# A change to a kernel

A Trainium2 kernel in raw Bass. Each change is traced through the code before it is run; then its result is given, and at the end why.

## The inputs

From the reference program:

~~~python
kernel_name = 'mk_adaln_ffn_d1_seqx_r4_cf9f3c'
_drawn_inputs = setup_inputs
def setup_inputs(seed: int=0):
    np.random.seed(seed)
    _w = jnp.asarray
    def _rec_inputs():
        import jax
        import jax.numpy as jnp
        _rk = jax.random.key(seed)
        x = -0.000125 + 0.9999 * jax.random.normal(jax.random.fold_in(_rk, 1), (128, 64, 256), jnp.float32)
        _lenS = 64 - jax.random.randint(jax.random.fold_in(_rk, 7), (128,), 0, max(1, 64 // 4) + 1, jnp.int32)
        _lenS2 = 64 - jax.random.randint(jax.random.fold_in(_rk, 8), (128,), 0, max(1, 64 // 4) + 1, jnp.int32)
        cond_1024 = 0.00513981 + 1.0024 * jax.random.normal(jax.random.fold_in(_rk, 11), (128, 256), jnp.float32)
        return (x, cond_1024)
    x, cond_1024 = _rec_inputs()
    def _L0_cond_setup():
        import jax, jax.numpy as jnp
        import numpy as np
        IN_FEATURES = 256
        OUT_FEATURES = 256
        BATCH = 32
        SEQ = 256
        EPS = 1e-08
        key = jax.random.key(seed)
        k1, k2, k3 = jax.random.split(key, 3)
        Efou = jax.random.normal(k1, (BATCH, SEQ, IN_FEATURES), dtype=jnp.float32)
        y = jax.random.normal(k2, (BATCH, IN_FEATURES), dtype=jnp.float32)
        weight = jax.random.normal(k3, (IN_FEATURES, OUT_FEATURES), dtype=jnp.float32)
        return {'Efou': Efou, 'y': y, 'weight': weight}
    _L0_cond_all = _L0_cond_setup()
    _L0_cond_in = {k: v for k, v in _L0_cond_all.items() if k in ('weight',)}
    del _L0_cond_all
    def _L0_ffn_setup():
        import jax, jax.numpy as jnp
        import numpy as np
        TOP_K = 2
        CAP_FACTOR = 1.25
        def _gelu(x):
            return 0.5 * x * (1.0 + jnp.tanh(jnp.sqrt(2.0 / jnp.pi) * (x + 0.044715 * x ** 3)))
        key = jax.random.key(seed)
        ks = jax.random.split(key, 6)
        B, S, D, F, E = (4, 512, 256, 1024, 8)
        return {'hidden_states': jax.random.normal(ks[0], (B, S, D), dtype=jnp.float32), 'wr': jax.random.normal(ks[1], (E, D), dtype=jnp.float32) * 0.02, 'w1': jax.random.normal(ks[2], (E, D, F), dtype=jnp.float32) * 0.02, 'b1': jnp.zeros((E, F), dtype=jnp.float32), 'w2': jax.random.normal(ks[3], (E, F, D), dtype=jnp.float32) * 0.02, 'b2': jnp.zeros((E, D), dtype=jnp.float32)}
    _L0_ffn_all = _L0_ffn_setup()
    _L0_ffn_in = {k: v for k, v in _L0_ffn_all.items() if k in ('wr', 'w1', 'b1', 'w2', 'b2')}
    del _L0_ffn_all
    return {'x': x, 'cond_1024': cond_1024, 'L0_cond_weight': _L0_cond_in['weight'], 'L0_ffn_wr': _L0_ffn_in['wr'], 'L0_ffn_w1': _L0_ffn_in['w1'], 'L0_ffn_b1': _L0_ffn_in['b1'], 'L0_ffn_w2': _L0_ffn_in['w2'], 'L0_ffn_b2': _L0_ffn_in['b2']}
def setup_inputs(seed=0):
    import zlib
    import numpy as np
    out = dict(_drawn_inputs(seed))
    spreads = {'L0_ffn_b1': (0.0, 0.305), 'L0_ffn_b2': (0.0, 0.1)}
    factors = {}
    for name, (base, spread) in spreads.items():
        noise = np.random.default_rng([zlib.crc32(name.encode()), seed]).standard_normal(out[name].shape)
        drawn = base * np.exp(spread * noise) if base else spread * noise
        out[name] = jnp.asarray(drawn.astype(out[name].dtype))
    for name, factor in factors.items():
        out[name] = (out[name] * factor).astype(out[name].dtype)
    return out
~~~

## The kernel

This version passes the check below. Parts that the changes do not touch are left out, as marked.

~~~python
from contextlib import ExitStack
import numpy as np
import concourse.bass as bass
from concourse import mybir
F32 = mybir.dt.float32
F32R = mybir.dt.float32r
BF16 = mybir.dt.bfloat16
F16 = mybir.dt.float16
I32 = mybir.dt.int32
ALU = mybir.AluOpType
ACT = mybir.ActivationFunctionType
AX_X = mybir.AxisListType.X
P = 128
B, S, D = 128, 64, 256
E, F, TOP_K = 8, 1024, 2
T = B * S
CAP = max(8, int(max(1, T * TOP_K // E) * 1.25))
KC = D // P
FC = F // P
EPS = 1e-8
TILES = 4
ROWS = TILES * P
GROUPS = T // ROWS
GB = ROWS // S
JOINED = 4
SETS = GROUPS // JOINED
TS = JOINED * TILES
X_RING = 4
ROW_RING = 2
HOT_RING = 3
M_RING = 3
GATE_AT = P
UPPER_AT = P + E
# ... lines 34 to 45 stand in the diff
LAG = 2
MAGIC = float(3 << 22)
# ... lines 48 to 58 stand in the diff
assert COLS * P < NO_SLOT and MID <= 1 << 11 and SETS % 2 == 0
def build(nc, x, x_t, cond_t, w, wr_t, w1, b1_t, w2, b2, ident, tri, expert_low, slot_base, middle_ids, lanes,
          early_consts, plan_consts, slot_consts, out):
    hidden = nc.dram_tensor("hidden", [T + PAD, ROW], F32, kind="Internal").ap()
    x_cols = x_t.rearrange("(k p) (g n) -> g p k n", p=P, n=ROWS)
# ... lines 64 to 67 left out
    with ExitStack() as ctx:
        def sb(name, shape, dt=F32):
            return ctx.enter_context(nc.sbuf_tensor("sb_" + name, shape, dt))
        def sem(name):
            return ctx.enter_context(nc.semaphore(name))
        bank = [ctx.enter_context(nc.psum_tensor(f"bank{i}", [P, 512], F32)) for i in range(8)]
# ... lines 74 to 81 left out
        lane_sb = sb("lanes", [P, COLS, TILES], F16)
        w_sb = sb("w", [P, KC, D])
        wsq_sb = sb("wsq", [P, KC, D])
        b1_sb = sb("b1", [P, E * FC])
        b2_sb = sb("b2", [P, E * D])
# ... lines 87 to 97 stand in the diff
        plan_f = sb("plan_f", [P, E + 1])
        valid = sb("valid", [P, E, TILES_E])
        upper = sb("upper", [P, E, TILES_E])
        lower_list = sb("lower_list", [P, COLS])
        ids = sb("ids", [P, EARLY_TILES + COLS], I32)
        short = sb("short", [P, EARLY_TILES])
# ... lines 104 to 109 stand in the diff
        root_t = sb("root_t", [P, KC * B])
        tmp_t = sb("tmp_t", [P, KC * B])
        d_t = sb("d_t", [P, KC, B])
        x_in = [sb(f"x{i}", [P, KC, ROWS]) for i in range(X_RING)]
        hid_t = [sb(f"hid_t{i}", [P, KC, ROWS]) for i in range(2)]
        rows = [sb(f"rows{i}", [P, TS, ROW]) for i in range(ROW_RING)]
        RE = [P, TS, E]
        rest = sb("rest", RE)
# ... lines 118 to 122 left out
        before = sb("before", [P, E], BF16)
        slot_e = sb("slot_e", RE)
        over = sb("over", RE)
# ... lines 126 to 138 left out
        xg = sb("xg", [P, SUBS, ROW])
        gates = sb("gates", [P, 2 * SUBS * E])
        gather_ids = sb("gather_ids", [P, SUBS], I32)
        add_ids = sb("add_ids", [P, SUBS], I32)
        ids_ring = sb("ids_ring", [P, 4 * SUBS], I32)
# ... lines 144 to 146 left out
        h_raw_sb = sb("h_raw", [P, RING * SLOTS])
        h_raw = [h_raw_sb[:, i * SLOTS:(i + 1) * SLOTS] for i in range(RING)]
        h_hi = [sb(f"h_hi{i}", [P, SLOTS], F32R) for i in range(RING)]
        h_lo = [sb(f"h_lo{i}", [P, SLOTS], F32R) for i in range(RING)]
# ... lines 151 to 157 left out
        LAST_SET = GROUPS - JOINED
        def lane_hot(g):
# ... lines 160 to 162 left out
            at = (g - LAST_SET) % 2 * (TOP_K * P * TILES)
# ... lines 164 to 175 left out
        pad_zero = sem("pad_zero")
# ... lines 177 to 212 left out
        plan_step = sem("plan_step")
        plan_ready = sem("plan_ready")
# ... lines 215 to 218 left out
        gather_listed = sem("gather_listed")
# ... lines 220 to 229 left out
        h_ready = sem("h_ready")
        y_done = sem("y_done")
        y_read = sem("y_read")
        y_ready = sem("y_ready")
        added = sem("added")
# ... lines 235 to 245 left out
        COUNT_AT = TS * E
        HALF_AT = COUNT_AT + E
        THIRD_AT = HALF_AT + E
# ... lines 249 to 262 stand in the diff
            def load_x(g):
                sp.dma_start(x_in[g % X_RING][:, :, :], x_cols[g, :, :, :]).then_inc(x_loaded[g % X_RING], 16)
            def copy_x(g):
                sp.dma_start(out_copy[g, :, :], x_copy[g, :, :]).then_inc(out_written, 16)
            def load_weights(e):
                sp.dma_start(w_raw[:, 0:WCOLS].rearrange("p (k f) -> p k f", k=KC),
                             w1_rows[e, :, :, :]).then_inc(w_loaded, 16)
                sp.dma_start(w_raw[:, WCOLS:2 * WCOLS].rearrange("p (c d) -> p c d", c=FC),
                             w2_rows[e, :, :, :]).then_inc(w_loaded, 16)
            load_x(0)
            sp.dma_start(w_sb[:, :, :], w.rearrange("(k p) o -> p k o", p=P)).then_inc(w_in, 16)
            for g in range(1, X_RING):
# ... lines 275 to 281 stand in the diff
            def store_rows(s):
                sp.wait_ge(rows_ready, s + 1)
                sp.dma_start(hidden[PAD + s * TS * P:PAD + (s + 1) * TS * P, :].rearrange("(j p) c -> p j c", p=P),
                             rows[s % ROW_RING][:, :, :]).then_inc(rows_stored[s % ROW_RING], 16)
            for g in range(X_RING, GROUPS):
# ... lines 287 to 303 left out
            sp.wait_ge(w_lo_done, PIECES)
            load_weights(1)
            with sp.Fori(0, E - 2) as e:
                sp.wait_ge(w_lo_done, PIECES * (e + 2))
                load_weights(e + 2)
            sp.wait_ge(plan_ready, 1)
            n_all = all_blocks(sp)
            sp.wait_ge(added, n_all * (16 * SUBS))
# ... lines 312 to 353 stand in the diff
            gather(2)
            next_block(1, SUBS, 2)
            pool.wait_ge(out_written, out_filled)
            pool.wait_ge(early_ready, 2)
            pool.wait_ge(rows_stored[0], 32)
            next_block(2, 2 * SUBS, 3)
            adds(0)
# ... lines 361 to 380 stand in the diff
            for _ in range(WARM):
                pe.matmul(bank[6][:, 0:P], ones_sb[:, :], ones_sb[:, :], start=True, stop=True)
            pe.wait_ge(set_dve, 4)
            for o in range(KC):
                for k in range(KC):
                    last = pe.matmul(bank[7][:, o * B:(o + 1) * B], wsq_sb[:, k, o * P:(o + 1) * P],
                                     ysq_t[:, k, :], start=(k == 0), stop=(k == KC - 1))
            last.then_inc(set_pe, 1)
            def modulate(g):
# ... lines 390 to 394 left out
                for o in range(KC):
# ... lines 396 to 398 left out
                    for k in range(KC):
                        mm = pe.matmul(m_bank[c % M_RING][:, :], w_sb[:, k, o * P:(o + 1) * P],
                                       x_in[g % X_RING][:, k, :], start=(k == 0), stop=(k == KC - 1))
                    mm.then_inc(m_done, 1)
# ... lines 403 to 415 left out
            def positions(s):
# ... lines 417 to 429 left out
                pe.matmul(pos_bank[:, 0:TS * E].rearrange("p (j e) -> p j e", e=E), ones_sb[:, :],
                          before[:, :].unsqueeze(1).to_broadcast(RE), start=False, stop=True).then_inc(pos_done, 1)
            def list_slots(g):
# ... lines 433 to 439 left out
                for c in range(TOP_K):
                    for j in range(TILES):
                        mm = pe.matmul(list_part[part], lane_hot(g)[:, c, :, j],
# ... lines 443 to 445 left out
                mm.then_inc(listed, 1)
            pe.wait_ge(w_in, 16)
            modulate(0)
            for g in range(1, GROUPS):
# ... lines 450 to 461 left out
                if g == 3 * JOINED:
                    pe.wait_ge(counted, 2)
                    pe.matmul(pos_bank[:, HALF_AT:HALF_AT + E], ones_sb[:, :], before[:, :],
                              start=True, stop=True).then_inc(half_counted, 1)
                if g == GROUPS - 1:
# ... lines 467 to 533 stand in the diff
            transpose_block()
            turn_back(GROUPS - 1)
            list_slots(LAST_SET - 2)
            list_slots(LAST_SET - 1)
            pe.wait_ge(w_lo_done, PIECES)
            pe.wait_ge(xt_ready, KC)
            pe.wait_ge(row_copied, GROUPS * TILES)
# ... lines 541 to 565 stand in the diff
            for at in (0, P + 2 * E):
                act.dma_start(back_sb[:, at:at + P], ident).then_inc(const_in, 16)
# ... lines 568 to 574 left out
            def scale_x(g):
                act.wait_ge(x_loaded[g % X_RING], 16 * (g // X_RING + 1))
                for i in range(GB):
                    cols = x_in[g % X_RING][:, 0, i * S:(i + 1) * S]
                    b = g * GB + i
                    ins = act.mul(cols, cols, ys_t[:, 0, b:b + 1])
                ins.then_inc(xs_lower, 1)
# ... lines 582 to 584 left out
            def split_piece(u, i, n_loaded):
                if i == 0:
                    act.wait_ge(w_loaded, n_loaded)
                cols = slice(i * PIECE, (i + 1) * PIECE)
                act.copy(w_hi[u][:, cols], w_raw[:, cols]).then_inc(w_hi_done, 1)
# ... lines 590 to 601 left out
            def scale_hidden(g):
# ... lines 603 to 605 left out
                for i in range(GB):
                    cols = slice(i * S, (i + 1) * S)
                    b = g * GB + i
                    ins = act.mul(hid_t[g % 2][:, 0, cols], m_bank[KC * g % M_RING][:, cols], d_t[:, 0, b:b + 1])
                ins.then_inc(hid_lower, 1)
            def split_rows(b):
                act.wait_ge(t_done, b + 1)
                for k in range(KC):
                    act.copy(xt_hi[:, k * SLOTS:(k + 1) * SLOTS], x_bank[k][:, 0:SLOTS]).then_inc(xt_hi_done, 1)
            act.wait_ge(set_dve, 10)
            scale_hidden(0)
            for g in range(GROUPS):
# ... lines 618 to 623 left out
                if g == GROUPS - 1:
                    split_rows(0)
                copy_back(g)
                if 2 <= g < 2 + PIECES:
                    split_piece(0, g - 2, 32)
# ... lines 629 to 643 stand in the diff
                    if piece0 is not None and f in SPLIT_AT:
                        split_piece(1 - u, piece0 + SPLIT_AT.index(f), 32 * (e + 2))
# ... lines 646 to 673 stand in the diff
                return tile[:, k, g * GB:(g + 1) * GB].unsqueeze(2).to_broadcast([P, GB, S])
            dve.memset(empty_sb[:, 0:1], 0.0).then_inc(zeros, 1)
# ... lines 676 to 683 left out
            dve.tensor_scalar(ys_flat, ys_flat, scale, None, ALU.mult).then_inc(set_dve, 1)
            dve.wait_ge(set_dve, 2)
            dve.tensor_tensor(ysq_flat, ys_flat, ys_flat, ALU.mult).then_inc(set_dve, 1)
            dve.wait_ge(w_in, 16)
            dve.tensor_tensor(wsq_sb[:, :, :], w_sb[:, :, :], w_sb[:, :, :], ALU.mult).then_inc(set_dve, 1)
            def scale_x(g):
                dve.wait_ge(x_loaded[g % X_RING], 16 * (g // X_RING + 1))
                cols = x_in[g % X_RING][:, 1, :].rearrange("p (b s) -> p b s", s=S)
                dve.tensor_tensor(cols, cols, by_batch(ys_t, 1, g), ALU.mult).then_inc(xs_upper, 1)
            scale_x(0)
            cols0 = x_in[0][:, 0, :].rearrange("p (b s) -> p b s", s=S)
            dve.tensor_tensor(cols0, cols0, by_batch(ys_t, 0, 0), ALU.mult).then_inc(xs_first, 1)
            dve.wait_ge(set_pe, 1)
            dve.tensor_scalar(var_t[:, :], bank[7][:, 0:KC * B], EPS, None, ALU.add).then_inc(set_dve, 1)
# ... lines 698 to 701 left out
            dve.tensor_tensor(tmp_t[:, :], root_t[:, :], root_t[:, :], ALU.mult).then_inc(set_dve, 1)
            dve.wait_ge(set_dve, 7)
            dve.tensor_tensor(tmp_t[:, :], tmp_t[:, :], var_t[:, :], ALU.mult).then_inc(set_dve, 1)
            dve.wait_ge(set_dve, 8)
            dve.tensor_scalar(tmp_t[:, :], tmp_t[:, :], -0.5, 1.5, ALU.mult, ALU.add).then_inc(set_dve, 1)
            dve.wait_ge(set_dve, 9)
            dve.tensor_tensor(d_flat, tmp_t[:, :], root_t[:, :], ALU.mult).then_inc(set_dve, 1)
# ... lines 709 to 711 left out
            def split_piece(u, i, count):
                cols = slice(i * PIECE, (i + 1) * PIECE)
# ... lines 714 to 720 left out
            def whole(make, *args):
                with nc.allow_low_precision(reason="whole numbers below 2**24"):
                    return make(*args)
# ... lines 724 to 791 left out
            def one_hot(hot, n, of, g):
                at = g % JOINED * TILES
# ... lines 794 to 832 left out
            def list_third_block():
# ... lines 834 to 844 left out
                whole(dve.tensor_tensor, ids[:, more], early_ids[:, more], spare[:, more], ALU.min).then_inc(early_ready, 1)
                blocks = short[:, :].rearrange("p (k s) -> p s k", s=SUBS)[:, 0, :]
                dve.tensor_reduce(missing[:, :], blocks, AX_X, ALU.add).then_inc(early_step, 1)
# ... lines 848 to 867 left out
            totals = pos_bank[:, COUNT_AT:COUNT_AT + E]
            def base_of_slots():
# ... lines 870 to 873 left out
                dve.scalar_tensor_tensor(upper[:, :, :], upper[:, :, :], float(HALF), over_experts(2), ALU.mult,
                                         ALU.add).then_inc(base_step, 1)
                dve.wait_ge(base_step, 2)
                dve.tensor_tensor(upper[:, :, :], upper[:, :, :], valid[:, :, :], ALU.mult).then_inc(base_step, 1)
                dve.wait_ge(base_step, 3)
                dve.tensor_tensor(upper[:, :, :], upper[:, :, :], lower_list[:, :].rearrange("p (e t) -> p e t", e=E),
                                  ALU.add).then_inc(base_step, 1)
            def plan_blocks():
                dve.wait_ge(base_step, 4)
# ... lines 883 to 913 stand in the diff
                    dve.wait_ge(xt_hi_done, b * KC + (k + 1))
                    dve.tensor_tensor(xt_lo[:, rows_k], x_bank[k][:, 0:SLOTS], xt_hi[:, rows_k].bitcast(F32),
                                      ALU.subtract).then_inc(xt_ready, 1)
            def take_gates(b, first=False):
                if not first:
                    dve.wait_ge(y_ready, b * SUBS - SUBS)
# ... lines 920 to 929 stand in the diff
            choose(SETS - 1)
            set_gates(SETS - 1)
            split_chunk(0, 0)
# ... lines 933 to 950 stand in the diff
                        base_of_slots()
                    if f == 6 and not last:
                        split_rows(b + 1)
                        take_gates(b + 1, first=isinstance(b, int) and b == 0)
                    if piece0 is not None and f in SPLIT_AT:
                        i = piece0 + SPLIT_AT.index(f)
                        split_piece(1 - u, i, PIECES * (e + 1) + (i + 1))
                if isinstance(b, int) and b == 1:
                    plan_blocks()
                if not last:
# ... lines 961 to 998 stand in the diff
    return {
        "ident": np.eye(P, dtype=np.float32),
        "tri": (p[:, None] <= p[None, :]).astype(np.float32),
        "expert_low": np.tile(np.arange(E, dtype=np.float32) - E, (P, 1)),
        "slot_base": np.tile(np.arange(E, dtype=np.float32) * (TILES_E * P) - 1, (P, 1)),
# ... lines 1004 to 1010 stand in the diff
    import concourse.bacc as bacc
    from concourse.bass_utils import run_bass_kernel_spmd
# ... lines 1013 to 1026 left out
    args = [nc.dram_tensor(k, v.shape, mybir.dt.from_np(v.dtype), kind="ExternalInput").ap()
            for k, v in arrays.items()]
    out = nc.dram_tensor("out_rows", (T + PAD, D), F32, kind="ExternalOutput").ap()
# ... lines 1030 to 1032 left out
~~~

## The check

Each version is built for the chip and then run in the instruction-level simulator with its race detector on. The run must end, and the outputs must be finite and agree with the reference within bounds. A version can fail by a data race, a semaphore race, a deadlock, NaN or inf, wrong values, a read of memory that it has not written, or a refusal by the build. The simulator fills memory that was never written with NaN and refuses most reads of bytes that still belong to an earlier tile.

## Change 1, to the kernel above

~~~diff
--- before.py
+++ after.py
@@ -34,12 +34,17 @@
 ROW = 2 * P + E
 SUBS = 3
 SLOTS = SUBS * P
-BLOCKS = -(-CAP // SLOTS)
-LEAST = 4
+SHORT = 2
+FEW_ROWS = 16
+LEAST = 5
+LONG_LEAST = 3
+BLOCKS_FOR = {13: (3, 2), 14: (3, 3), 15: (3, 3), 16: (4, 2), 17: (3, 4), 18: (4, 3), 19: (5, 2), 20: (4, 4)}
 EARLY = 3
 EARLY_TILES = EARLY * SUBS
 FIRST_LEAST = EARLY + 2
-TILES_E = BLOCKS * SUBS
+assert FIRST_LEAST == LEAST
+FULL = CAP // P
+TILES_E = -(-FULL // SUBS) * SUBS
 COLS = E * TILES_E
 HALF = T // 2
 MID = HALF // 2
@@ -48,11 +53,11 @@
 RING = 4
 H_BANKS = 2
 OPEN = 2
-assert ROWS == 512 and T % (4 * ROWS) == 0 and BLOCKS < 16 and LEAST * SLOTS <= CAP and 3 * COLS <= 512
+assert ROWS == 512 and T % (4 * ROWS) == 0 and CAP % P == 0 and max(BLOCKS_FOR) == FULL and 3 * COLS <= 512
 WCOLS = KC * F
 PIECE = 512
 PIECES = 2 * WCOLS // PIECE
-PAD = SUBS * P
+PAD = (SUBS + 1) * P
 NO_SLOT = float(1 << 16)
 WARM = 44
 BIG = 3.0e38
@@ -87,11 +92,14 @@
         warm_sb = sb("warm", [P, 1])
         b1_now = [sb(f"b1_now{u}", [P, FC]) for u in range(2)]
         empty_sb = sb("empty", [P, ROW])
-        plan_sb = sb("plan_consts", [P, BLOCKS + (E + 1) * E + E])
+        plan_sb = sb("plan_consts", [P, FULL + (E + 1) * E + 2 * E * FULL])
         early_sb = sb("early_consts", [P, 2 * EARLY_TILES])
         slot_sb = sb("slot_consts", [P, 3, TILES_E])
-        steps_e = sb("steps_e", [P, E, BLOCKS])
-        count_e = sb("count_e", [P, E + 1])
+        steps_e = sb("steps_e", [P, E, FULL])
+        more_e = sb("more_e", [P, 2, E, FULL])
+        count_e = sb("count_e", [P, 2, E])
+        blocks_e = sb("blocks_e", [P, E])
+        field_e = sb("field_e", [P, E + 1])
         sums_e = sb("sums_e", [P, E + 1, E])
         before_e = sb("before_e", [P, E + 1])
         plan = sb("plan", [P, 2 * (E + 1) + 1], I32)
@@ -104,6 +112,7 @@
         spare = sb("spare", [P, EARLY_TILES])
         early_ids = sb("early_ids", [P, EARLY_TILES])
         missing = sb("missing", [P, 1])
+        spare_row = sb("spare_row", [P, 1], I32)
         ys_t = sb("ys_t", [P, KC, B])
         ysq_t = sb("ysq_t", [P, KC, B])
         var_t = sb("var_t", [P, KC * B])
@@ -249,14 +258,14 @@
         x_bank = [bank[0], bank[1]]
         y_bank = [bank[2][:, 0:D], bank[2][:, 256:256 + D], bank[6][:, 0:D]]
         h_bank = [bank[4], bank[5]]
-        out_filled = 16 * (SUBS + GROUPS)
+        out_filled = 16 * (PAD // P + GROUPS)
         def plan_of(eng, e):
-            both = eng.value_load(plan[0:1, bass.ds(e, 1)], min_val=0)
-            before = both // 16
-            return before, before + both % 16 + LEAST
+            all_three = eng.value_load(plan[0:1, bass.ds(e, 1)], min_val=0)
+            before = all_three // 256
+            return before, before + all_three % 16 + LONG_LEAST, before + all_three // 16 % 16 + LEAST
         def all_blocks(eng, less=0):
             at = less * (E + 1) + E
-            return eng.value_load(plan[0:1, at:at + 1], min_val=16 * (E * LEAST - less * LAG)) // 16
+            return eng.value_load(plan[0:1, at:at + 1], min_val=256 * (E * LEAST - less * LAG)) // 256
         block = ctx.enter_context(nc.Block())
         @block.sync
         def _(sp):
@@ -275,7 +284,7 @@
                 load_x(g)
             sp.wait_ge(zeros, 1)
             sp.wait_ge(set_dve, 1)
-            for s in range(SUBS):
+            for s in range(PAD // P):
                 sp.dma_start(hidden[s * P:(s + 1) * P, :], empty_sb[:, :]).then_inc(pad_zero, 16)
                 sp.dma_start(out[s * P:(s + 1) * P, :], empty_sb[:, 0:D]).then_inc(out_written, 16)
             load_weights(0)
@@ -312,42 +321,47 @@
             sp.sem_inc(sp_paced)
         @block.gpsimd
         def _(pool):
-            def list_block(k, tile):
-                block_ids = ids[:, bass.ds(tile, SUBS)]
-                pool.tensor_copy(gather_ids[:, :], block_ids)
-                pool.tensor_copy(ids_ring[:, bass.ds((k % 4) * SUBS, SUBS)], block_ids).then_inc(gather_listed, 1)
-            def gather(sets=SETS):
+            def list_block(k, tile, subs=SUBS):
+                block_ids = ids[:, bass.ds(tile, subs)]
+                pool.tensor_copy(gather_ids[:, 0:subs], block_ids)
+                if subs < SUBS:
+                    pool.tensor_copy(gather_ids[:, subs:], spare_row[:, :])
+                    pool.tensor_copy(ids_ring[:, bass.ds((k % 4) * SUBS + subs, 1)], spare_row[:, :])
+                pool.tensor_copy(ids_ring[:, bass.ds((k % 4) * SUBS, subs)], block_ids).then_inc(gather_listed, 1)
+            def gather(sets=SETS, subs=SUBS):
                 for s in range(SUBS):
+                    n = P if s < subs else FEW_ROWS
                     pool.indirect_dma_start(
-                        xg[:, s, :], None, hidden[0:PAD + sets * TS * P, :],
-                        bass.IndirectOffsetOnAxis(gather_ids[:, s:s + 1], axis=0),
+                        xg[0:n, s, :], None, hidden[0:PAD + sets * TS * P, :],
+                        bass.IndirectOffsetOnAxis(gather_ids[0:n, s:s + 1], axis=0),
                     ).then_inc(gathered, 16)
-            def adds(b):
+            def adds(b, subs=SUBS):
                 pool.tensor_copy(add_ids[:, :], ids_ring[:, bass.ds((b % 4) * SUBS, SUBS)]).then_inc(add_listed, 1)
                 pool.wait_ge(add_listed, b + 1)
                 pool.sem_inc(pool_paced)
                 for s in range(SUBS):
                     pool.wait_ge(y_ready, b * SUBS + (s + 1))
                     pool.sem_inc(pool_paced)
+                    n = P if s < subs else FEW_ROWS
                     pool.indirect_dma_start(
-                        out, bass.IndirectOffsetOnAxis(add_ids[:, s:s + 1], axis=0),
-                        y[s][:, :], None, compute_op=ALU.add,
+                        out, bass.IndirectOffsetOnAxis(add_ids[0:n, s:s + 1], axis=0),
+                        y[s][0:n, :], None, compute_op=ALU.add,
                     ).then_inc(added, 16)
                 pool.wait_ge(added, b * (16 * SUBS) + 16 * SUBS)
                 pool.sem_inc(y_free, SUBS)
-            def next_block(k, tile, sets=SETS):
+            def next_block(k, tile, sets=SETS, subs=SUBS):
                 pool.wait_ge(t_done, k)
                 pool.sem_inc(pool_paced)
                 pool.wait_ge(meta_done, k)
                 pool.sem_inc(pool_paced)
-                list_block(k, tile)
+                list_block(k, tile, subs)
                 pool.wait_ge(gather_listed, k + 1)
                 pool.sem_inc(pool_paced)
-                gather(sets)
+                gather(sets, subs)
             pool.sem_inc(y_free, 1)
             pool.wait_ge(early_ready, 1)
             list_block(0, 0)
-            pool.wait_ge(pad_zero, 16 * SUBS)
+            pool.wait_ge(pad_zero, 16 * (PAD // P))
             pool.wait_ge(rows_stored[0], 16)
             pool.wait_ge(rows_stored[1], 16)
             pool.wait_ge(gather_listed, 1)
@@ -361,20 +375,24 @@
             pool.wait_ge(ids_ready, 1)
             pool.wait_ge(plan_ready, 1)
             pool.wait_ge(rows_stored[1], 32)
-            _, end = plan_of(pool, 0)
+            _, _, end = plan_of(pool, 0)
             filled = pool.value_load(plan[0:1, 2 * (E + 1):2 * (E + 1) + 1], min_val=0, max_val=EARLY)
             with pool.Fori(1, end - LAG) as b:
                 next_block(b + LAG, (b - 1 + filled) * SUBS + EARLY_TILES)
                 adds(b)
             with pool.Fori(1, E) as e:
-                both = pool.value_load(plan[0:1, bass.ds(e + (E + 1), 1)], min_val=0)
-                start = both // 16
-                with pool.Fori(start, start + both % 16 + LEAST) as b:
-                    next_block(b + LAG, e * TILES_E + (b - start) * SUBS + EARLY_TILES)
+                start, short_at, end = plan_of(pool, e + (E + 1))
+                tile = e * TILES_E + EARLY_TILES
+                with pool.Fori(start, short_at) as b:
+                    next_block(b + LAG, tile + (b - start) * SUBS)
+                    adds(b)
+                tile = tile + (short_at - start) * SUBS
+                with pool.Fori(short_at, end) as b:
+                    next_block(b + LAG, tile + (b - short_at) * SHORT, subs=SHORT)
                     adds(b)
             rest = all_blocks(pool, less=1)
             for i in range(LAG):
-                adds(rest + i)
+                adds(rest + i, SHORT)
         @block.tensor
         def _(pe):
             pe.wait_ge(ones_set, 1)
@@ -467,67 +485,67 @@
                     pe.wait_ge(counted, 3)
                     pe.matmul(pos_bank[:, THIRD_AT:THIRD_AT + E], ones_sb[:, :], before[:, :],
                               start=True, stop=True)
-            def transpose_block():
+            def transpose_block(subs=SUBS):
                 for k in range(KC):
-                    for s in range(SUBS):
+                    for s in range(subs):
                         mm = pe.transpose(x_bank[k][:, s * P:(s + 1) * P],
                                           xg[:, s, k * UPPER_AT:k * UPPER_AT + P], ident_sb)
                 mm.then_inc(t_done, 1)
-            def first_product(u, f):
-                h = h_bank[f % H_BANKS][:, 0:SLOTS]
+            def first_product(u, f, subs=SUBS):
+                h = h_bank[f % H_BANKS][:, 0:subs * P]
                 for k in range(KC):
                     cols = slice(k * F + f * P, k * F + (f + 1) * P)
-                    rows = slice(k * SLOTS, (k + 1) * SLOTS)
+                    rows = slice(k * SLOTS, k * SLOTS + subs * P)
                     pe.matmul(h, w_hi[u][:, cols], xt_hi[:, rows], start=(k == 0), stop=False)
                     pe.matmul(h, w_hi[u][:, cols], xt_lo[:, rows], start=False, stop=False)
                     mm = pe.matmul(h, w_lo[u][:, cols], xt_hi[:, rows], start=False, stop=(k == KC - 1))
                 mm.then_inc(h_open, 1)
-            def second_product(u, f):
+            def second_product(u, f, subs=SUBS):
                 cols = slice(WCOLS + f * D, WCOLS + (f + 1) * D)
-                for s in range(SUBS):
+                for s in range(subs):
                     hi = h_hi[f % RING][:, s * P:(s + 1) * P]
                     lo = h_lo[f % RING][:, s * P:(s + 1) * P]
                     y = y_bank[s]
                     pe.matmul(y, hi, w_hi[u][:, cols], start=(f == 0 and s != 1), stop=False, skip_group_check=True)
                     pe.matmul(y, hi, w_lo[u][:, cols], start=False, stop=False, skip_group_check=True)
                     mm = pe.matmul(y, lo, w_hi[u][:, cols], start=False, stop=(f == FC - 1), skip_group_check=True)
-                    if f == FC - 1:
-                        mm.then_inc(y_done, 1)
+                    if f == FC - 1 and s > 0:
+                        mm.then_inc(y_done, SUBS - subs + 1)
             def bank_read(b, f):
                 pe.wait_ge(gelu_done, b * FC + (f + 1))
             def chunk_split(b, f):
                 pe.wait_ge(h_ready, b * FC + (f + 1))
             TURN = 3
-            def one_block(u, u_next, b, weights=None):
+            def one_block(u, u_next, b, weights=None, subs=SUBS, subs_next=SUBS):
                 bank_read(b, 0)
-                first_product(u, 2)
+                first_product(u, 2, subs)
                 for f in range(3, FC):
                     bank_read(b, f - 2)
-                    first_product(u, f)
+                    first_product(u, f, subs)
                     if f == 3:
                         pe.wait_ge(y_read, b * SUBS + SUBS)
                     if f - 3 == TURN and u_next is not None:
                         pe.wait_ge(gathered, b * (16 * SUBS) + 32 * SUBS)
-                        transpose_block()
+                        transpose_block(subs_next)
                     chunk_split(b, f - 3)
-                    second_product(u, f - 3)
+                    second_product(u, f - 3, subs)
                     if isinstance(b, int) and b < 2 and f % 2 == 1 and f >= 5:
                         list_slots(LAST_SET + 2 * b + (f - 5) // 2)
                 chunk_split(b, FC - 3)
-                second_product(u, FC - 3)
+                second_product(u, FC - 3, subs)
                 if u_next is not None:
                     if weights is not None:
                         pe.wait_ge(w_lo_done, weights)
                     pe.wait_ge(xt_ready, b * KC + 2 * KC)
                     bank_read(b, FC - 2)
-                    first_product(u_next, 0)
+                    first_product(u_next, 0, subs_next)
                 chunk_split(b, FC - 2)
-                second_product(u, FC - 2)
+                second_product(u, FC - 2, subs)
                 if u_next is not None:
                     bank_read(b, FC - 1)
-                    first_product(u_next, 1)
+                    first_product(u_next, 1, subs_next)
                 chunk_split(b, FC - 1)
-                second_product(u, FC - 1)
+                second_product(u, FC - 1, subs)
             pe.wait_ge(gathered, 16 * SUBS)
             pe.wait_ge(hid_lower, GROUPS)
             pe.wait_ge(hid_upper, GROUPS)
@@ -541,25 +559,30 @@
             for f in range(OPEN):
                 first_product(0, f)
             positions(SETS - 1)
-            def expert(u, e, start, end):
-                with pe.Fori(start, end - 1) as b:
+            def expert(u, e, start, short_at, end):
+                with pe.Fori(start, short_at - 1) as b:
                     one_block(u, u, b)
+                one_block(u, u, short_at - 1, subs_next=SHORT)
+                with pe.Fori(short_at, end - 1) as b:
+                    one_block(u, u, b, subs=SHORT, subs_next=SHORT)
                 if e is None:
-                    one_block(u, None, end - 1)
+                    one_block(u, None, end - 1, subs=SHORT)
                 else:
-                    one_block(u, 1 - u, end - 1, PIECES * (e + 2))
+                    one_block(u, 1 - u, end - 1, PIECES * (e + 2), subs=SHORT)
             for b in range(EARLY):
                 one_block(0, 0, b)
             pe.wait_ge(plan_ready, 1)
-            _, end = plan_of(pe, 0)
-            expert(0, 0, EARLY, end)
+            _, _, end = plan_of(pe, 0)
+            with pe.Fori(EARLY, end - 1) as b:
+                one_block(0, 0, b)
+            one_block(0, 1, end - 1, PIECES * 2)
             with pe.Fori(0, E // 2 - 1) as pair:
                 for u in (1, 0):
                     e = pair * 2 + (2 - u)
-                    start, end = plan_of(pe, e)
-                    expert(u, e, start, end)
-            start, end = plan_of(pe, E - 1)
-            expert(1, None, start, end)
+                    start, short_at, end = plan_of(pe, e)
+                    expert(u, e, start, short_at, end)
+            start, short_at, end = plan_of(pe, E - 1)
+            expert(1, None, start, short_at, end)
         @block.scalar
         def _(act):
             act.dma_start(ys_t[:, :, :], cond_t.rearrange("(k p) b -> p k b", p=P)).then_inc(cond_in, 16)
@@ -629,15 +652,15 @@
             odds(SETS - 1)
             act.wait_ge(late_in, 16 * LATE)
             act.activation(warm_sb[:, :], empty_sb[:, 0:1], ACT.Gelu_apprx_tanh)
-            def gelu(u, b, f):
+            def gelu(u, b, f, subs=SUBS):
                 act.wait_ge(h_open, b * FC + (f + 1))
-                for h in (h_raw[f % RING], h_hi[f % RING][:, :]):
-                    ins = act.activation(h, h_bank[f % H_BANKS][:, 0:SLOTS], ACT.Gelu_apprx_tanh,
+                for h in (h_raw[f % RING], h_hi[f % RING]):
+                    ins = act.activation(h[:, 0:subs * P], h_bank[f % H_BANKS][:, 0:subs * P], ACT.Gelu_apprx_tanh,
                                          bias=b1_now[u][:, f:f + 1])
                 ins.then_inc(gelu_done, 1)
-            def one_block(u, e, b, piece0, last=False):
+            def one_block(u, e, b, piece0, last=False, subs=SUBS):
                 for f in range(FC):
-                    gelu(u, b, f)
+                    gelu(u, b, f, subs)
                     if f == 6 and not last:
                         act.wait_ge(h_open, b * FC + FC)
                         split_rows(b + 1)
@@ -646,28 +669,33 @@
             def bias(u, e):
                 act.copy(b1_now[u][:, :], b1_sb[:, bass.ds(e * FC, FC)]).then_inc(bias_now, 1)
                 act.wait_ge(bias_now, e + 1)
-            def expert(u, e, start, end):
+            def expert(u, e, start, short_at, end):
                 for j in range(2):
                     one_block(u, e, start + j, j * len(SPLIT_AT))
-                with act.Fori(start + 2, end) as b:
+                with act.Fori(start + 2, short_at) as b:
                     one_block(u, e, b, None)
+                if short_at is not end:
+                    with act.Fori(short_at, end) as b:
+                        one_block(u, e, b, None, subs=SHORT)
             bias(0, 0)
             for b in range(EARLY - 1):
                 one_block(0, 0, b, None)
             act.wait_ge(plan_ready, 1)
-            _, end = plan_of(act, 0)
-            expert(0, 0, EARLY - 1, end)
+            _, _, end = plan_of(act, 0)
+            expert(0, 0, EARLY - 1, end, end)
             with act.Fori(0, E // 2 - 1) as pair:
                 for u in (1, 0):
                     e = pair * 2 + (2 - u)
                     bias(u, e)
-                    start, end = plan_of(act, e)
-                    expert(u, e, start, end)
+                    start, short_at, end = plan_of(act, e)
+                    expert(u, e, start, short_at, end)
             bias(1, E - 1)
-            start, end = plan_of(act, E - 1)
-            with act.Fori(start, end - 1) as b:
+            start, short_at, end = plan_of(act, E - 1)
+            with act.Fori(start, short_at) as b:
                 one_block(1, E - 1, b, None)
-            one_block(1, E - 1, end - 1, None, last=True)
+            with act.Fori(short_at, end - 1) as b:
+                one_block(1, E - 1, b, None, subs=SHORT)
+            one_block(1, E - 1, end - 1, None, last=True, subs=SHORT)
         @block.vector
         def _(dve):
             def by_batch(tile, k, g):
@@ -883,31 +911,42 @@
                 dve.wait_ge(listed, GROUPS)
                 whole(dve.tensor_tensor, ids[:, EARLY_TILES:], list_part[2], upper[:, :, :].rearrange("p e t -> p (e t)"),
                       ALU.add).then_inc(ids_ready, 1)
-                dve.tensor_tensor(steps_e[:, :, :], totals.unsqueeze(2).to_broadcast([P, E, BLOCKS]),
-                                  plan_sb[:, 0:BLOCKS].unsqueeze(1).to_broadcast([P, E, BLOCKS]),
-                                  ALU.is_gt).then_inc(plan_step, 1)
+                EF = [P, E, FULL]
+                earlier = plan_sb[:, FULL:FULL + (E + 1) * E].rearrange("p (a e) -> p a e", e=E)
+                adding = plan_sb[:, FULL + (E + 1) * E:].rearrange("p (v e t) -> p v e t", v=2, e=E)
+                dve.tensor_tensor(steps_e[:, :, :], totals.unsqueeze(2).to_broadcast(EF),
+                                  plan_sb[:, 0:FULL].unsqueeze(1).to_broadcast(EF), ALU.is_gt).then_inc(plan_step, 1)
                 dve.wait_ge(plan_step, 1)
-                dve.tensor_reduce(count_e[:, 0:E], steps_e[:, :, :], AX_X, ALU.add)
-                dve.memset(count_e[:, E:E + 1], 0.0).then_inc(plan_step, 1)
+                dve.tensor_tensor(more_e[:, :, :, :], adding, steps_e[:, :, :].unsqueeze(1).to_broadcast([P, 2, E, FULL]),
+                                  ALU.mult).then_inc(plan_step, 1)
                 dve.wait_ge(plan_step, 2)
+                dve.memset(field_e[:, E:E + 1], 0.0)
+                dve.tensor_reduce(count_e[:, :, :], more_e[:, :, :, :], AX_X, ALU.add).then_inc(plan_step, 1)
+                dve.wait_ge(plan_step, 3)
                 dve.wait_ge(early_step, 6)
-                dve.tensor_tensor(count_e[:, 0:1], count_e[:, 0:1], missing[:, :], ALU.add).then_inc(plan_step, 1)
                 whole(dve.tensor_scalar, plan[:, 2 * (E + 1):], missing[:, :], -1.0, float(EARLY), ALU.mult, ALU.add)
-                dve.wait_ge(plan_step, 3)
-                dve.tensor_tensor(count_e[:, 0:E], count_e[:, 0:E], plan_sb[:, BLOCKS + (E + 1) * E:], ALU.max).then_inc(plan_step, 1)
+                whole(dve.tensor_scalar, spare_row[:, :], slot_sb[:, 1, SUBS - 1:SUBS], float(P), None, ALU.add)
+                dve.tensor_tensor(count_e[:, :, 0:1], count_e[:, :, 0:1], missing[:, :].unsqueeze(1).to_broadcast([P, 2, 1]),
+                                  ALU.add).then_inc(plan_step, 1)
                 dve.wait_ge(plan_step, 4)
-                dve.tensor_tensor(sums_e[:, :, :], count_e[:, 0:E].unsqueeze(1).to_broadcast([P, E + 1, E]),
-                                  plan_sb[:, BLOCKS:BLOCKS + (E + 1) * E].rearrange("p (a e) -> p a e", e=E),
+                dve.tensor_scalar(count_e[:, 0, 0:1], count_e[:, 0, 0:1], -float(LEAST), 0.0, ALU.add, ALU.max)
+                dve.tensor_scalar(count_e[:, 1, 0:1], count_e[:, 1, 0:1], -float(LONG_LEAST), float(LEAST - LONG_LEAST),
+                                  ALU.add, ALU.max).then_inc(plan_step, 1)
+                dve.wait_ge(plan_step, 5)
+                dve.tensor_scalar(blocks_e[:, :], count_e[:, 0, :], float(LEAST), None, ALU.add)
+                dve.scalar_tensor_tensor(field_e[:, 0:E], count_e[:, 0, :], 16.0, count_e[:, 1, :],
+                                         ALU.mult, ALU.add).then_inc(plan_step, 1)
+                dve.wait_ge(plan_step, 6)
+                dve.tensor_tensor(sums_e[:, :, :], blocks_e[:, :].unsqueeze(1).to_broadcast([P, E + 1, E]), earlier,
                                   ALU.mult).then_inc(plan_step, 1)
-                dve.wait_ge(plan_step, 5)
+                dve.wait_ge(plan_step, 7)
                 dve.tensor_reduce(before_e[:, :], sums_e[:, :, :], AX_X, ALU.add).then_inc(plan_step, 1)
-                dve.tensor_scalar(count_e[:, 0:E], count_e[:, 0:E], -float(LEAST), None, ALU.add).then_inc(plan_step, 1)
-                dve.wait_ge(plan_step, 7)
-                whole(dve.scalar_tensor_tensor, plan[:, 0:E + 1], before_e[:, :], 16.0, count_e[:, :], ALU.mult, ALU.add)
-                dve.scalar_tensor_tensor(plan_f[:, :], before_e[:, :], 16.0, count_e[:, :],
+                dve.wait_ge(plan_step, 8)
+                whole(dve.scalar_tensor_tensor, plan[:, 0:E + 1], before_e[:, :], 256.0, field_e[:, :], ALU.mult, ALU.add)
+                dve.scalar_tensor_tensor(plan_f[:, :], before_e[:, :], 256.0, field_e[:, :],
                                          ALU.mult, ALU.add).then_inc(plan_step, 1)
-                dve.wait_ge(plan_step, 8)
-                whole(dve.tensor_scalar, plan[:, E + 1:2 * (E + 1)], plan_f[:, :], -16.0 * LAG, None, ALU.add).then_inc(plan_ready, 1)
+                dve.wait_ge(plan_step, 9)
+                whole(dve.tensor_scalar, plan[:, E + 1:2 * (E + 1)], plan_f[:, :], -256.0 * LAG, None, ALU.add).then_inc(plan_ready, 1)
             def split_rows(b):
                 for k in range(KC):
                     rows_k = slice(k * SLOTS, (k + 1) * SLOTS)
@@ -920,10 +959,11 @@
                 dve.wait_ge(gathered, b * (16 * SUBS) + 16 * SUBS)
                 into = gates[:, bass.ds((b % 2) * (SUBS * E), SUBS * E)].rearrange("p (s e) -> p s e", e=E)
                 dve.tensor_copy(into, xg[:, :, GATE_AT:GATE_AT + E]).then_inc(meta_done, 1)
-            def split_chunk(b, f):
+            def split_chunk(b, f, subs=SUBS):
+                cols = slice(0, subs * P)
                 dve.wait_ge(gelu_done, b * FC + (f + 1))
-                dve.tensor_tensor(h_lo[f % RING][:, :], h_raw[f % RING],
-                                  h_hi[f % RING][:, :].bitcast(F32), ALU.subtract).then_inc(h_ready, 1)
+                dve.tensor_tensor(h_lo[f % RING][:, cols], h_raw[f % RING][:, cols],
+                                  h_hi[f % RING][:, cols].bitcast(F32), ALU.subtract).then_inc(h_ready, 1)
             dve.sem_inc(y_read, SUBS)
             split_rows(0)
             take_gates(0, first=True)
@@ -933,18 +973,20 @@
             find_slots(SETS - 1)
             split_chunk(0, 1)
             list_third_block()
-            def add_bias(e, b, s):
+            def signals(s, subs):
+                return SUBS - s if s == subs - 1 else 1
+            def add_bias(e, b, s, subs):
                 dve.wait_ge(y_free, b * SUBS + 1)
-                dve.wait_ge(y_done, b * SUBS + max(s + 1, 2))
+                dve.wait_ge(y_done, b * 2 + max(s, 1))
                 dve.tensor_tensor(y[s][:, :], y_bank[s], b2_sb[:, bass.ds(e * D, D)],
-                                  ALU.add).then_inc(y_read, 1)
-            def weigh(e, b, s):
-                dve.wait_ge(y_read, b * SUBS + (SUBS + s + 1))
+                                  ALU.add).then_inc(y_read, signals(s, subs))
+            def weigh(e, b, s, subs):
+                dve.wait_ge(y_read, b * SUBS + (SUBS + s + signals(s, subs)))
                 dve.tensor_scalar(y[s][:, :], y[s][:, :], gates[:, bass.ds((b % 2) * (SUBS * E) + s * E + e, 1)],
-                                  None, ALU.mult).then_inc(y_ready, 1)
-            def one_block(u, e, b, piece0, last=False):
+                                  None, ALU.mult).then_inc(y_ready, signals(s, subs))
+            def one_block(u, e, b, piece0, last=False, subs=SUBS):
                 for f in range(2, FC):
-                    split_chunk(b, f)
+                    split_chunk(b, f, subs)
                     if isinstance(b, int) and b < 2 and f in (2, 4):
                         list_group(LAST_SET + 2 * b + f // 2 - 1)
                     if isinstance(b, int) and b == 1 and f == 5:
@@ -961,38 +1003,46 @@
                     split_chunk(b + 1, 0)
                 if isinstance(b, int) and b == 0:
                     dve.wait_ge(b2_in, 16)
-                for s in range(SUBS):
-                    add_bias(e, b, s)
+                for s in range(subs):
+                    add_bias(e, b, s, subs)
                     if last:
-                        weigh(e, b, s)
+                        weigh(e, b, s, subs)
                 if not last:
                     split_chunk(b + 1, 1)
-                    for s in range(SUBS):
-                        weigh(e, b, s)
-            def expert(u, e, start, end):
+                    for s in range(subs):
+                        weigh(e, b, s, subs)
+            def expert(u, e, start, short_at, end):
                 for j in range(2):
                     one_block(u, e, start + j, j * len(SPLIT_AT))
-                with dve.Fori(start + 2, end) as b:
+                with dve.Fori(start + 2, short_at) as b:
                     one_block(u, e, b, None)
+                if short_at is not end:
+                    with dve.Fori(short_at, end) as b:
+                        one_block(u, e, b, None, subs=SHORT)
             for b in range(EARLY - 1):
                 one_block(0, 0, b, None)
-            _, end = plan_of(dve, 0)
-            expert(0, 0, EARLY - 1, end)
+            _, _, end = plan_of(dve, 0)
+            expert(0, 0, EARLY - 1, end, end)
             with dve.Fori(0, E // 2 - 1) as pair:
                 for u in (1, 0):
                     e = pair * 2 + (2 - u)
-                    start, end = plan_of(dve, e)
-                    expert(u, e, start, end)
-            start, end = plan_of(dve, E - 1)
-            with dve.Fori(start, end - 1) as b:
+                    start, short_at, end = plan_of(dve, e)
+                    expert(u, e, start, short_at, end)
+            start, short_at, end = plan_of(dve, E - 1)
+            with dve.Fori(start, short_at) as b:
                 one_block(1, E - 1, b, None)
-            one_block(1, E - 1, end - 1, None, last=True)
+            with dve.Fori(short_at, end - 1) as b:
+                one_block(1, E - 1, b, None, subs=SHORT)
+            one_block(1, E - 1, end - 1, None, last=True, subs=SHORT)
 def constants():
     p = np.arange(P)
     tile = np.arange(TILES_E)
-    more_than = np.arange(BLOCKS) * SLOTS
+    more_than = np.arange(FULL) * P
     earlier = np.arange(E)[None, :] < np.arange(E + 1)[:, None]
-    least = np.where(np.arange(E) == 0, FIRST_LEAST, LEAST)
+    least = min(BLOCKS_FOR)
+    blocks = np.array([(a + b - LEAST, a - LONG_LEAST) for a, b in (BLOCKS_FOR[max(n, least)] for n in range(FULL + 1))])
+    adding = np.tile(np.diff(blocks, axis=0).T[:, None, :], (1, E, 1))
+    adding[:, 0, :] = np.arange(FULL) % SUBS == 0
     slot_pos = p[:, None] + P * tile[None, :]
     spare_id = p[:, None] + P * (tile[None, :] % SUBS)
     block_end = np.tile(np.repeat((np.arange(EARLY) + 1) * SLOTS, SUBS), (P, 1))
@@ -1004,7 +1054,7 @@
         "middle_ids": (np.arange(T // P)[None, :] * P % HALF + p[:, None] - MID).astype(np.float16),
         "lanes": np.tile(np.repeat(np.arange(COLS), TILES).astype(np.float16), (P, 1)),
         "early_consts": np.concatenate([block_end, spare_id[:, 0:EARLY_TILES] + NO_SLOT], 1).astype(np.float32),
-        "plan_consts": np.tile(np.concatenate([more_than, earlier.ravel(), least]).astype(np.float32), (P, 1)),
+        "plan_consts": np.tile(np.concatenate([more_than, earlier.ravel(), adding.ravel()]).astype(np.float32), (P, 1)),
         "slot_consts": np.concatenate([np.where(slot_pos < CAP, slot_pos, NO_SLOT), spare_id, PAD + MID - spare_id], 1).astype(np.float32),
     }
 def kernel(x, cond_1024, L0_cond_weight, L0_ffn_wr, L0_ffn_w1, L0_ffn_b1, L0_ffn_w2, L0_ffn_b2):
~~~

### Trace

1. Hunks in order.
- Constants: BLOCKS goes; SHORT=2, FEW_ROWS=16, LEAST=5, LONG_LEAST=3, BLOCKS_FOR and FULL arrive; PAD grows by one tile.
- SBUF: plan_sb and steps_e widen, count_e is reshaped; more_e, blocks_e, field_e and spare_row are new.
- plan_of decodes three fields in base 16/256; `out_filled` and the sync-engine fill loop follow PAD.
- Pool: list_block, gather, adds and next_block take `subs`; loops split at short_at.
- PE: transposes, both products, y_done counts and expert loops take `subs`.
- ACT: gelu width and loops. DVE: plan_blocks, split_chunk, y_read/y_ready counts, loops. Host: plan_consts.

2. Constants. T=8192 and CAP=2560, so FULL=20, TILES_E=21 and COLS=168; 3*168=504 fits 512. The asserts hold: 2560%128=0, max key 20, FIRST_LEAST=3+2=5. TILES_E was 7*3=21 before, so listing geometry does not move.

3. Does each BLOCKS_FOR entry cover its tiles? 13: 9+4=13. 14 and 15: 9+6=15. 16: 12+4. 17: 9+8. 18: 12+6. 19: 15+4. 20: 12+8. All cover and none exceeds 21 tiles. Every entry has at least 3 long and 2 short blocks, and at least 5 in total.

4. Host table: `blocks` rows are (a+b-5, a-3), giving (0,0) up to n=13, then (1,0),(1,0),(1,1),(2,0),(2,1),(2,2),(3,1). `np.diff` has shape (20,2); transposed and tiled it is (2,8,20). steps_e for t is `totals > 128*t`, so summing the differences over true steps gives blocks[n]. Negative differences still telescope. Width 20+72+320=412 equals `FULL + (E + 1) * E + 2 * E * FULL`; `earlier` starts at 20, `adding` at 92.

5. Expert 0: `adding[:, 0, :]` fills both rows with t%3==0, so each count is ceil(n/3), plus missing. Row 0 becomes max(c-5,0), row 1 max(c-3,2). Then 5+row0 = 3+row1, so short_at would equal end; only end is used. Fields stay below 16, as c is at most 7+3=10. Packing `before*256 + 16*count0 + count1` decodes correctly. Field E is the memset 0, so all_blocks divides cleanly. The lagged half subtracts 512, and its entry 0 is never loaded.

6. plan_blocks semaphores: increments are steps 1, more 2, reduce 3, missing 4, clamp 5, field 6, sums 7, before 8, plan_f 9. Waits run 1 to 9 in step. Un-incremented writes (the field_e memset, first clamp, blocks_e, spare_row, and those of `plan[:, 2 * (E + 1):]` and `plan[:, 0:E + 1]`) each precede an incremented instruction on the same engine whose count is awaited before a consumer; the strict-FIFO vector queue supports that. The new four-dim multiply has three free dims, of which the outer pair folds; every operand is SBUF. `totals` stays the single PSUM input of its instruction.

7. spare_row = slot_sb[:,1,2]+128 = p+384, rows 384..511, inside PAD=512 and zeroed by the fourth fill DMA. Pool waits `16 * (PAD // P)` = 64 before gathering and out_filled = 16*(4+GROUPS) before adding. spare_row is written before plan_ready, and Pool's short listings come after its plan_ready wait. The wait that covers slot_sb's load stands in left-out lines.

8. Pool, e=1, before=6, n=14 (3 long, 3 short): start=4, short_at=7, end=10. The first loop lists blocks 6,7,8 at tile offsets 0,3,6; the second lists 9,10,11 at offsets 9,11,13. It ends at tile 14, within 21. adds(4..9) trail by two. Some adds handle a short block with the default width: ids_ring column 2 then holds all 128 spare rows, so y[2] lands on rows 384..511. The final two adds use SHORT, and the last expert always ends with two short blocks.

9. Duplicate accumulate rows? The Trainium skill's page on DMA says repeated indices within one DMA, or overlapping accumulates, lose additions. Unused slots carry p+128*(tile%3); two adjacent tiles differ mod 3, and spare_row is a fourth tile. One block's three DMAs are disjoint, and between blocks `added` is awaited in full. The new PAD tile closes this.

10. Stale data: a short block gathers only 16 rows of xg[:,2]. take_gates copies all three subs, but earlier full blocks wrote them. y[2] was written by expert 0, whose blocks are all long. Values there are finite and reach pad rows only. Each DMA still adds 16, so `gathered` and `added` keep 48 per block.

11. PE: short transposes write x_bank columns 0..255, while ACT and DVE split 0..383. Do cleared written-bits make the last third unreadable? The PSUM page says a first_mm clears bits and leaves the data, readable by VectorE and ScalarE. The columns hold older transposes. xt columns 256..383 are then recomputed but not multiplied, since `rows` ends at `k * SLOTS + subs * P`.

12. y_done: a long block adds 1 at s=1 and 1 at s=2; a short one adds 2 at s=1, so 2 per block. DVE waits `b * 2 + max(s, 1)`: s=0 and s=1 need the first, s=2 the second. s=0 and s=1 share bank 2, so both reads wait for s=1, and as matmuls complete in program order that wait covers both. The start flag stays off for s=1, as the bank's single clear at s=0 requires.

13. y_read: `signals(1,2)` = 2, so 3 per block with the initial 3. Short weigh s=1 waits b*3+3+1+2 = b*3+6, exactly reached. y_ready also gets 3, and Pool's waits 1,2,3 are met. PE's `b * SUBS + SUBS` and DVE's `y_free` wait b*3+1 keep their meaning.
An increment of 2 on a compute instruction is new among the printed lines. The Trainium skill lists compute increments as by 1; nothing printed shows the builder rejecting 2.

14. DVE's lookahead `split_chunk(b + 1, 0)` and `(b + 1, 1)` use full width even when block b+1 is short. ACT then wrote only 256 columns of the slot; the rest holds older finite values, ordered by earlier gelu_done counts. h_lo's tail is overwritten, but PE read it in second_product(4) and (5). Those precede second_product(6) and (7) and the first_product(b+1) that feeds each gelu: chunk 0 follows second_product(5), chunk 1 follows second_product(6). No conflict. After a short block the next expert begins long, and full width is what it needs.

15. Loop agreement for before=6, short_at=9, end=12. PE: 6..7 long, 8 long with short next, 9..10 short, 11 short with long next. ACT and DVE: 6,7 with pieces, 8 long, 9..11 short. Expert 0: PE 3..end-2 then end-1; ACT and DVE 2,3 then 4..end-1, with end at least 5. The last expert matches too, with `last=True` on end-1.

16. Space: more_e adds 1280 B, plan_sb 1300, steps_e 416, the rest a few hundred; about 3 KiB. Left-out buffers prevent a full total.

17. Weighing: no wrong count, uncovered row or unordered access was found. The riskiest new access is the accumulate from unwritten-this-block y[2], closed by spare_row's own PAD tile and by `pool.wait_ge(added, b * (16 * SUBS) + 16 * SUBS)`. Remaining doubt lies in increments of 2 and unseen space or register limits. The forecast is that it passes.

Verdict before the run: it passes the check (chance of passing: 83 in 100).

### Result

The version passed the check. It also gave the right result on a Trainium2 chip.

## Why change 1 passed

A near version failed with a data race:

~~~text
RaceCondition: Single-core race (core 0)
READ(out_rows) without proper synchronization with prior op WRITE(out_rows) that updates added to 1232, but this READ only waited on added >= 1200. Both are SDMA packets (numbered per (queue, engine) ring, over the whole run, in the order their producers registered them): prior is packet #160 on SWDGE queue 0 (qPoolDynamic) engine 0; current is packet #161 on SWDGE queue 0 (qPoolDynamic) engine 0: same ring (engine 0), but no packet from #160 up to (not including) #161 carries DMB, and a bit on the later packet itself orders nothing before it. Remedy: DMB on the earlier packet (or one between  [cut]
[cut]
~~~

From that version to this one:

~~~diff
--- before.py
+++ after.py
@@ -58,5 +58,5 @@
 PIECE = 512
 PIECES = 2 * WCOLS // PIECE
-PAD = SUBS * P
+PAD = (SUBS + 1) * P
 NO_SLOT = float(1 << 16)
 WARM = 44
@@ -259,5 +259,5 @@
         y_bank = [bank[2][:, 0:D], bank[2][:, 256:256 + D], bank[6][:, 0:D]]
         h_bank = [bank[4], bank[5]]
-        out_filled = 16 * (SUBS + GROUPS)
+        out_filled = 16 * (PAD // P + GROUPS)
         def plan_of(eng, e):
             all_three = eng.value_load(plan[0:1, bass.ds(e, 1)], min_val=0)
@@ -285,5 +285,5 @@
             sp.wait_ge(zeros, 1)
             sp.wait_ge(set_dve, 1)
-            for s in range(SUBS):
+            for s in range(PAD // P):
                 sp.dma_start(hidden[s * P:(s + 1) * P, :], empty_sb[:, :]).then_inc(pad_zero, 16)
                 sp.dma_start(out[s * P:(s + 1) * P, :], empty_sb[:, 0:D]).then_inc(out_written, 16)
@@ -362,5 +362,5 @@
             pool.wait_ge(early_ready, 1)
             list_block(0, 0)
-            pool.wait_ge(pad_zero, 16 * SUBS)
+            pool.wait_ge(pad_zero, 16 * (PAD // P))
             pool.wait_ge(rows_stored[0], 16)
             pool.wait_ge(rows_stored[1], 16)
@@ -926,5 +926,5 @@
                 dve.wait_ge(early_step, 6)
                 whole(dve.tensor_scalar, plan[:, 2 * (E + 1):], missing[:, :], -1.0, float(EARLY), ALU.mult, ALU.add)
-                whole(dve.tensor_copy, spare_row[:, :], slot_sb[:, 1, SUBS - 1:SUBS])
+                whole(dve.tensor_scalar, spare_row[:, :], slot_sb[:, 1, SUBS - 1:SUBS], float(P), None, ALU.add)
                 dve.tensor_tensor(count_e[:, :, 0:1], count_e[:, :, 0:1], missing[:, :].unsqueeze(1).to_broadcast([P, 2, 1]),
                                   ALU.add).then_inc(plan_step, 1)
~~~

A short block still issues three accumulates into `out`: `adds` waits for `added` only after all three, so their rows must be disjoint. Unused slots carry `spare_id`, p + 128*(tile % 3), which covers rows 0 to 383. The third column comes from `spare_row`. Here `float(P)` is added to tile 2's spare id, giving rows 384 to 511, a fourth tile made real by `PAD = (SUBS + 1) * P` and zeroed through `range(PAD // P)`.

The near version copied tile 2's spare id unchanged, giving rows 256 to 383. Short blocks advance two tiles at a time, so the second sub-block can sit on a tile that is 2 mod 3, such as offset 14 after starts 9, 11, 13. Its unused slots then name the same rows as `spare_row`.

The message fits: 1200 = 25*48 is everything before block 25. The second accumulate of that block brings `added` to 1232, and the READ is the next packet on the same ring, likely the third accumulate's, which waited only on 1200. The deciding rule is in the DMA skill page and the message: an accumulate reads and later writes its destination, and sharing a ring does not order two of them.

The trace in hindsight. The forecast was right. Step 9 decided it: it asked whether the spare rows of one block overlap and closed it with the fourth pad tile, which is the near version's fault. Step 6 has one false phrase, "of which the outer pair folds": the `steps_e` operand is broadcast over the dimension of size 2 with step 0, so only the inner E and FULL dimensions fold (8*20 = 160). Its conclusion, a legal operand, stands. Step 16 puts the remaining SBUF growth at a few hundred bytes; by the printed shapes it is 100 (`count_e` 28, `blocks_e` 32, `field_e` 36, `spare_row` 4), and its total of about 3 KiB stands. The result settles the doubts over increments of 2 (step 13) and space (step 16). Step 7 rested on a left-out wait for `slot_sb`; step 9 took the spare ids from the printed constants, while the lines that list the unused slots are only partly printed.

To carry over. When a block shape changes so that tiles no longer advance by a full block, recompute which filler rows each accumulating DMA of one block names, and check that those issued without a wait between them are disjoint.
